# A change to a kernel

A Trainium2 kernel in raw Bass. Each change is traced through the code before it is run; then its result is given, and at the end why.

## The inputs

From the reference program:

~~~python
kernel_name = 'mk_early_fusion_d2_tok_img1024_r4_2ac64b'
~~~

The reference program's inputs, by name, type and shape:

~~~text
x: float32 [32, 3, 224, 224]
txt: float32 [32, 128, 256]
L0_tok_W1: float32 [768, 256]
L0_tok_b1: float32 [256]
L0_tok_W2: float32 [256, 256]
L0_tok_b2: float32 [256]
L0_attn_ema_delta: float32 [256, 16, 1]
L0_attn_ema_alpha: float32 [256, 16, 1]
L0_attn_ema_beta: float32 [256, 16, 1]
L0_attn_ema_gamma: float32 [256, 16]
L0_attn_ema_omega: float32 [256]
L0_attn_ln_w: float32 [256]
L0_attn_ln_b: float32 [256]
L0_attn_Wv: float32 [512, 256]
L0_attn_bv: float32 [512]
L0_attn_Wmx: float32 [1152, 256]
L0_attn_bmx: float32 [1152]
L0_attn_Wh: float32 [256, 512]
L0_attn_bh: float32 [256]
L0_attn_qk_gamma: float32 [2, 128]
L0_attn_qk_beta: float32 [2, 128]
L0_attn_rot_alpha: float32 [1, 128]
L0_attn_rot_beta: float32 [1, 128]
L0_ffn_router_w: float32 [256, 8]
L0_ffn_w1: float32 [8, 256, 256]
L0_ffn_w2: float32 [8, 256, 256]
L0_ffn_shared_gate_up: float32 [256, 512]
L0_ffn_shared_down: float32 [256, 256]
L0_ffn_shared_gate_w: float32 [256, 1]
L1_attn_w_in: float32 [1336, 256]
L1_attn_w_out: float32 [256, 512]
L1_attn_dt_bias: float32 [8]
L1_attn_D: float32 [8]
L1_ffn_theta: float32 [256, 256]
L1_ffn_phi: float32 [256, 256]
L1_ffn_theta_noise: float32 [256, 256]
L1_ffn_phi_noise: float32 [256, 256]
~~~

## The kernel

This version passes the check below. Parts that the changes do not touch are left out, as marked.

~~~python
from contextlib import ExitStack
import numpy as np
# ... lines 3 to 8 stand in the diff
P = 128
IMGS, TOKS, D = 32, 324, 256
PATCHES, TEXT = 196, 128
KC = 768 // P
DC = D // P
HALF = PATCHES // 2
NSTATE = 16
# ... lines 16 to 18 left out
class Stage:
# ... lines 20 to 26 left out
    def sb(self, name, shape, dt=F32):
        return self.ctx.enter_context(self.nc.sbuf_tensor(f"{self.tag}_{name}", shape, dt))
    def ps(self, name, shape):
        return self.ctx.enter_context(self.nc.psum_tensor(f"{self.tag}_{name}", shape, F32))
    def sem(self, name):
        return self.ctx.enter_context(self.nc.semaphore(f"{self.tag}_{name}"))
    def block(self):
        return self.ctx.enter_context(self.nc.Block())
def taps_stage(nc, T, kpad):
    with Stage(nc, "taps") as s:
        par = s.sb("par", [P, 4, DC, NSTATE])
        om = s.sb("om", [P, DC, 1])
        sg = s.sb("sg", [P, 2, DC, NSTATE])
# ... lines 40 to 46 left out
        def _(sp):
            for n, name in enumerate(("delta", "alpha", "beta", "gamma")):
# ... lines 49 to 56 left out
        def _(act):
            act.wait_ge(loaded, 80)
            act.activation(sg[:], par[:, 0:2], ACT.Tanh, scale=0.5).then_inc(tanhs, 1)
        @block.vector
        def _(dve):
# ... lines 62 to 85 left out
def embed_stage(nc, T, h0, xn_t):
    with Stage(nc, "emb") as s:
        w1 = s.sb("w1", [P, KC, D])
        w2 = s.sb("w2", [P, DC, D])
# ... lines 90 to 95 left out
        ht = s.sb("ht", [P, 3, D])
        st, mv = s.sb("st", [P, 3, 6]), s.sb("mv", [P, 3, 2])
# ... lines 98 to 100 left out
        ln = s.sb("ln", [P, 6, 3])
        xn = s.sb("xn", [P, 3, D])
# ... lines 103 to 106 left out
        (weights, patches_in, text_in, hid_done, hid_silu, emb_done, ht_ready, init, stats, aggr, rstd, pool_step,
         normed, tr_done, xnt_ready, h0_out, xnt_out) = [s.sem(n) for n in (
# ... lines 109 to 115 left out
        def _(sp):
            for dst, src in ((w1[:], T["tok_W1"].rearrange("(k p) n -> p k n", p=P)),
# ... lines 118 to 123 left out
                sp.dma_start(dst, src).then_inc(weights, 16)
            sp.wait_ge(init, 4)
            with sp.Fori(0, IMGS) as i:
# ... lines 127 to 130 left out
                sp.dma_start(ht[:, 2, :], T["txt"][i]).then_inc(text_in, 16)
# ... lines 132 to 134 left out
        def _(pe):
# ... lines 136 to 152 left out
            def turn(n):
                pe.wait_ge(normed, 3 * n)
                pe.wait_ge(xnt_ready, 2 * n - 2)
# ... lines 156 to 170 left out
        def _(act):
            act.sem_inc(hid_silu, 2)
            act.sem_inc(xnt_ready, 2)
# ... lines 174 to 176 left out
            def silu(i):
                act.wait_ge(hid_done, i + 2)
                act.wait_ge(emb_done, i + 1)
                for f in range(DC):
                    act.activation(g[:, f, :], hid[:, f, :], ACT.Silu, bias=b1[:, f:f + 1]).then_inc(hid_silu, 1)
            def store_rows(i):
                act.wait_ge(ht_ready, i + 2)
                act.wait_ge(text_in, 16 * i + 16)
                act.dma_start(h0[i, 0:PATCHES, :].rearrange("(j p) d -> p j d", j=2),
                              ht[0:HALF, 0:2, :]).then_inc(h0_out, 16)
                act.dma_start(h0[i, PATCHES:TOKS, :], ht[:, 2, :]).then_inc(h0_out, 16)
            def affine(n):
                act.wait_ge(tr_done, n)
                act.wait_ge(xnt_out, 16 * n - 16)
                for c in range(DC):
                    act.activation(xnt[:, c, :], tr[c][:, 0:TOKS], ACT.Identity, bias=lnb[:, c:c + 1],
                                   scale=lnw[:, c:c + 1]).then_inc(xnt_ready, 1)
                act.wait_ge(xnt_ready, 2 * n)
# ... lines 195 to 205 left out
        def _(dve):
            dve.memset(ht[:], 0.0).then_inc(init, 1)
            dve.memset(neg[:], -0.5).then_inc(init, 1)
            dve.memset(eps[:], EPS).then_inc(init, 1)
            dve.sem_inc(init, 1)
# ... lines 211 to 213 left out
            dve.wait_ge(init, 4)
            with dve.Fori(0, IMGS) as i:
# ... lines 216 to 222 left out
                for j in range(3):
                    dve.bn_stats(st[:, j, :], ht[:, j, :]).then_inc(stats, 1)
# ... lines 225 to 227 left out
                for j in range(3):
                    dve.bn_aggr(mv[:, j, :], st[:, j, :]).then_inc(aggr, 1)
                dve.wait_ge(rstd, i + 2)
                dve.wait_ge(tr_done, i + 1)
                for j in range(3):
                    dve.tensor_scalar(xn[:, j, :], ht[:, j, :], mv[:, j, 0:1], ln[:, 5, j:j + 1],
                                      ALU.subtract, ALU.mult).then_inc(normed, 1)
        @block.gpsimd
        def _(pool):
# ... lines 237 to 240 left out
            pool.wait_ge(init, 4)
            with pool.Fori(0, IMGS) as i:
                pool.wait_ge(aggr, 3 * i + 3)
                pool.wait_ge(normed, 3 * i + 3)
                norm_chain(pool, mv, neg, eps, ln, pool_step, 6 * i).then_inc(rstd, 1)
def norm_chain(pool, mv, neg, eps, ln, step, base):
    var = mv[:, :, 1]
    pool.tensor_tensor(ln[:, 0, :], var, eps[:], ALU.add).then_inc(step, 1)
    pool.wait_ge(step, base + 1)
    pool.tensor_tensor(ln[:, 1, :], ln[:, 0, :], neg[:], ALU.pow).then_inc(step, 1)
    pool.wait_ge(step, base + 2)
    pool.tensor_tensor(ln[:, 2, :], ln[:, 1, :], ln[:, 1, :], ALU.mult).then_inc(step, 1)
    pool.wait_ge(step, base + 3)
    pool.tensor_tensor(ln[:, 3, :], ln[:, 2, :], var, ALU.mult).then_inc(step, 1)
    pool.wait_ge(step, base + 4)
    pool.tensor_tensor(ln[:, 3, :], ln[:, 3, :], eps[:], ALU.add).then_inc(step, 1)
    pool.wait_ge(step, base + 5)
    pool.tensor_tensor(ln[:, 4, :], ln[:, 3, :], neg[:], ALU.pow).then_inc(step, 1)
    pool.wait_ge(step, base + 6)
    return pool.tensor_tensor(ln[:, 5, :], ln[:, 4, :], ln[:, 1, :], ALU.mult)
def ema_stage(nc, T, kpad, xn_t, mx):
    QD = 4
    GQ = GROUPS // QD
    with Stage(nc, "ema") as s:
# ... lines 265 to 274 left out
        def _(sp):
# ... lines 276 to 286 left out
        def _(pool):
            pool.memset(toep[:], 0.0).then_inc(cleared, 1)
        @block.scalar
        def _(act):
# ... lines 291 to 295 left out
            for n, (dh, bc, k) in enumerate(work):
# ... lines 297 to 300 left out
                act.activation(o[:, t % 2].rearrange("p t (k d) -> p k d t", k=8)[:, k],
                               banks[n % 4][0:TC].rearrange("p g (j t) -> p (g j) t", j=4), ACT.Silu).then_inc(silu_done, 1)
        @block.tensor
        def _(pe):
            pe.wait_ge(toep_in, 64)
            for n, (dh, bc, k) in enumerate(work):
# ... lines 307 to 319 left out
EXPERTS = 8
MU, SIGMA = 0.707107, 0.282095
ERF_SCALE = 1.0 / (SIGMA * 2.0 ** 0.5)
COLS = 12
GRP = TOKS // COLS
N = COLS * IMGS
class Chain:
    def __init__(self, eng, sem, base):
        self.eng, self.sem, self.at = eng, sem, base
# ... lines 329 to 332 left out
def mix_stage(nc, T, h0, mx, h2):
    with Stage(nc, "mix") as s:
# ... lines 335 to 342 left out
        rot = s.sb("rot", [P, 4])
        trig = s.sb("trig", [P, 2, IMGS])
# ... lines 345 to 354 stand in the diff
        ebase = s.sb("ebase", [P, 3 * EXPERTS])
        ht, mt = s.sb("ht", [P, 3, D]), s.sb("mt", [P, 3, D])
        st, mv, ln = s.sb("st", [P, 3, 6]), s.sb("mv", [P, 3, 2]), s.sb("ln", [P, 6, 3])
        x1, xn, hx = s.sb("x1", [P, 3, D]), s.sb("xn", [P, 3, D]), s.sb("hx", [P, 3, D])
        mxt, xnt = s.sb("mxt", [P, DC, N]), s.sb("xnt", [P, DC, N])
        zt, rt = s.sb("zt", [P, N]), s.sb("rt", [P, 4, N])
        qt, kt = s.sb("qt", [P, N]), s.sb("kt", [P, N])
# ... lines 362 to 364 left out
        hrt = s.sb("hrt", [P, 4, N])
# ... lines 366 to 369 left out
        xft = s.sb("xft", [P, DC, N])
        lg = s.sb("lg", [P, 3, EXPERTS + 1])
        rs = s.sb("rs", [P, 3, 3])
        ex = s.sb("ex", [P, 2, 3, EXPERTS])
        pr = s.sb("pr", [P, 3, EXPERTS])
        cmp = s.sb("cmp", [P, 2, 3, EXPERTS * EXPERTS])
# ... lines 376 to 383 stand in the diff
        down = s.ps("down", [P, 2, 512])
        names = ("weights init rot_step bias_done ht_in mt_in stats aggr rstd pool_step x1_ready xn_ready hx_ready "
# ... lines 386 to 398 stand in the diff
                 (wv[:], T["wv"].rearrange("(c p) n -> p c n", p=P)),
                 (wzr[:], T["wzr"].rearrange("(c p) n -> p c n", p=P)),
                 (wuh[:], T["wuh"].rearrange("(c p) n -> p c n", p=P)),
# ... lines 402 to 418 stand in the diff
                    sp.dma_start(ht[IMGS * b:IMGS * (b + 1)],
                                 h0.rearrange("t (g j b) d -> g b t j d", j=3, b=4)[n, b]
# ... lines 421 to 424 left out
            sp.wait_ge(h2_out, 64 * GRP + 64)
        @block.tensor
        def _(pe):
            pe.wait_ge(weights, LOADED)
            def turn_in(n):
                pe.wait_ge(mt_in, 16 * n + 16)
                pe.wait_ge(xft_ready, 2 * n + 2)
                pe.wait_ge(hr_ready, 3 * n + 3)
                pe.wait_ge(route_step, NROUTE * n + 1)
                for c in range(DC):
                    for j in range(3):
                        mm = pe.transpose(bank[c][:, j * P:(j + 1) * P], mt[:, j, c * P:(c + 1) * P], ident[:])
                mm.then_inc(mt_turned, 1)
                pe.wait_ge(xn_ready, 3 * n + 3)
                pe.wait_ge(pre_ready, 3 * n + 3)
                for c in range(DC):
                    for j in range(3):
                        mm = pe.transpose(bank[2 + c][:, j * P:(j + 1) * P], xn[:, j, c * P:(c + 1) * P], ident[:])
                mm.then_inc(xn_turned, 1)
            def z_r(n, q):
                if q == 0:
                    pe.wait_ge(mxt_ready, 2 * n + 4)
                if q == 2:
                    pe.wait_ge(xnt_ready, 2 * n + 4)
                if q == 4:
                    pe.wait_ge(zr_silu, 5 * n + 1)
                for c in range(DC):
                    mm = pe.matmul(bank[q % 4][:, 0:N], wzr[:, c, q * P:(q + 1) * P], mxt[:, c, :],
                                   start=c == 0, stop=c == DC - 1)
                mm.then_inc(zr_done, 1)
            def scores(n):
                pe.wait_ge(qk_ready, 2 * n + 4)
                pe.wait_ge(zr_silu, 5 * n + 2)
                for j in range(3):
                    for b in range(4):
                        o = j * P + b * IMGS
                        mm = pe.matmul(bank[1][b * IMGS:(b + 1) * IMGS, j * IMGS:(j + 1) * IMGS],
                                       kt[:, o:o + IMGS], qt[:, o:o + IMGS], start=True, stop=True)
                mm.then_inc(sc_done, 1)
            def values(n):
                pe.wait_ge(zr_silu, 5 * n + 5)
                for j, k in enumerate((0, 2, 3)):
                    for c in range(DC):
                        mm = pe.matmul(bank[k][:, :], xnt[:, c, j * P:(j + 1) * P], wv[:, c, :],
                                       start=c == 0, stop=c == DC - 1)
                    mm.then_inc(v_done, 1)
            def attend(n):
                pe.wait_ge(at_ready, 4 * n + 4)
                pe.wait_ge(v_ready, 3 * n + 6)
                for j, k in enumerate((1, 0, 2)):
                    for f in range(4):
                        mm = pe.matmul(bank[k][:, f * P:(f + 1) * P], v[:, j, f * P:(f + 1) * P], at[:, j, :],
                                       start=True, stop=True)
                    mm.then_inc(av_done, 1)
            def update(n):
                for j, k in enumerate((3, 1, 0)):
                    pe.wait_ge(hr_ready, 3 * n + 6)
                    for c in range(DC):
                        pe.matmul(bank[k][:, :], mxt[:, c, j * P:(j + 1) * P], wuh[:, c, :], start=c == 0, stop=False,
                                  skip_group_check=True)
                    for f in range(4):
                        mm = pe.matmul(bank[k][:, D:], hrt[:, f, j * P:(j + 1) * P], wh[:, f, :],
                                       start=False, stop=f == 3, skip_group_check=True)
                    mm.then_inc(uh_done, 1)
            def turn_out(n):
                pe.wait_ge(xf_ready, 3 * n + 3)
                pe.wait_ge(pre_ready, 3 * n + 6)
                for c, k in enumerate((0, 2)):
# ... lines 493 to 495 left out
            def router(n):
                pe.wait_ge(xft_ready, 2 * n + 4)
                for j in range(3):
                    for c in range(DC):
                        mm = pe.matmul(bank[1][:, 16 * j:16 * j + EXPERTS + 1], xft[:, c, j * P:(j + 1) * P],
                                       wr[:, c, :], start=c == 0, stop=c == DC - 1)
                mm.then_inc(rt_done, 1)
# ... lines 503 to 528 stand in the diff
                for q in range(5):
                    z_r(n, q)
                scores(n)
                values(n)
                attend(n)
# ... lines 534 to 558 stand in the diff
            pe.matmul(bank[0][:, 0:IMGS], rotb[:, :, :].rearrange("p a b -> p (a b)"), rotated[:, 0, :],
                      start=True, stop=True).then_inc(bias_done, 1)
            pe.wait_ge(init, INIT)
            attention(0)
            router(0)
            with pe.Fori(0, GRP - 1) as m:
                body(m, m + 1)
# ... lines 566 to 571 stand in the diff
                act.wait_ge(mt_turned, n + 2)
                act.wait_ge(uh_done, 3 * n + 3)
                for c in range(DC):
                    act.activation(mxt[:, c, :], bank[c][:, 0:N], ACT.Copy).then_inc(mxt_ready, 1)
                act.wait_ge(xn_turned, n + 2)
                act.wait_ge(v_done, 3 * n + 3)
                for c in range(DC):
                    act.activation(xnt[:, c, :], bank[2 + c][:, 0:N], ACT.Identity, bias=lnb[:, c:c + 1],
                                   scale=lnw[:, c:c + 1]).then_inc(xnt_ready, 1)
            def evac_zr(n, q):
# ... lines 582 to 584 left out
                if q == 1:
                    act.wait_ge(hr_ready, 3 * n + 3)
                act.activation(zt[:] if q == 0 else rt[:, q - 1, :], bank[q % 4][:, 0:N], ACT.Silu,
                               bias=bzr[:, q:q + 1]).then_inc(zr_silu, 1)
            def silu_v(n):
                act.wait_ge(av_done, 3 * n + 3)
                for j in range(3):
                    act.wait_ge(vb_ready, 3 * n + j + 1)
                    act.activation(v[:, j, :], v[:, j, :], ACT.Silu).then_inc(v_ready, 1)
            def act_uh(n):
                for j in range(3):
                    act.wait_ge(pre_ready, 3 * n + j + 4)
                    act.activation(uh[:, j, 0:D], uh[:, j, 0:D], ACT.Tanh, scale=0.5).then_inc(uh_act, 1)
                    act.activation(uh[:, j, D:], uh[:, j, D:], ACT.Silu).then_inc(uh_act, 1)
            def evac_out(n):
# ... lines 600 to 605 stand in the diff
                act.activation(gate[:], lg[:, :, EXPERTS:], ACT.Tanh,
# ... lines 607 to 615 stand in the diff
                    act.dma_start(h2.rearrange("t (g j b) d -> g b t j d", j=3, b=4)[m, b],
                                  acc[IMGS * b:IMGS * (b + 1)]).then_inc(h2_out, 16)
            def attention(n):
                evac_in(n)
                for q in range(5):
                    evac_zr(n, q)
                silu_v(n)
                act_uh(n)
                evac_out(n)
# ... lines 625 to 645 stand in the diff
            attention(0)
            with act.Fori(0, GRP - 1) as m:
                body(m, m + 1)
            for e in range(9):
                silu_e(GRP - 1, e)
            store(GRP - 1)
# ... lines 652 to 661 stand in the diff
            pool.memset(eps[:], EPS).then_inc(init, 1)
            pool.memset(ebase[:], float(np.float32(np.e))).then_inc(init, 1)
            pool.memset(at[:], 0.0).then_inc(init, 1)
            pool.sem_inc(init, 1)
            pool.wait_ge(init, INIT)
            def rsqrt1(n):
                pool.wait_ge(aggr, 3 * n + 3)
                pool.wait_ge(hx_ready, n + 1)
# ... lines 670 to 678 stand in the diff
                pool.tensor_tensor(ln2[:, 1, :], ln2[:, 0, :], neg[:], ALU.pow).then_inc(rstd2, 1)
            def exps(n):
                pool.wait_ge(route_step, NROUTE * n + 4)
                pool.tensor_tensor(ex[:, 1].rearrange("p j e -> p (j e)"), ebase[:],
# ... lines 683 to 695 stand in the diff
            one(dve.scalar_tensor_tensor(rotated[:, 0, :], trig[:, 0, :], rot[:, 0:1], rotated[:, 1, :],
                                         ALU.mult, ALU.add))
            one(dve.tensor_scalar(rotated[:, 1, :], trig[:, 1, :], rot[:, 3:4], None, ALU.mult))
            one(dve.scalar_tensor_tensor(rotated[:, 2, :], trig[:, 0, :], rot[:, 2:3], rotated[:, 1, :],
                                         ALU.mult, ALU.add))
            one(dve.tensor_copy(rotb[:], rotated[:, 2:3, :].broadcast_to([P, 4, IMGS])))
            one(dve.tensor_tensor(buh[:, D:], buh[:, D:], bh[:], ALU.add))
            dve.wait_ge(bias_done, 1)
            dve.tensor_scalar(biasc[:, 0, :], bank[0][:, 0:IMGS], ERF_SCALE, -MU * ERF_SCALE,
# ... lines 705 to 711 stand in the diff
                dve.wait_ge(rstd, n + 1)
                dve.wait_ge(stats, 3 * n + 3)
# ... lines 714 to 728 stand in the diff
                dve.wait_ge(zr_silu, 5 * n + 1)
                dve.wait_ge(sc_done, n + 1)
                dve.tensor_scalar(qt[:], zt[:], qk[:, 0:1], qk[:, 2:3], ALU.mult, ALU.add).then_inc(qk_ready, 1)
                dve.tensor_scalar(kt[:], zt[:], qk[:, 1:2], qk[:, 3:4], ALU.mult, ALU.add).then_inc(qk_ready, 1)
            def erf(n):
# ... lines 734 to 751 left out
                dve.wait_ge(av_done, 3 * n + 3)
# ... lines 753 to 757 left out
            def bias_v(n):
                dve.wait_ge(av_done, 3 * n + 3)
                for j, k in enumerate((0, 2, 3)):
                    dve.wait_ge(v_done, 3 * n + j + 4)
                    dve.tensor_tensor(v[:, j, :], bank[k][:, :], bv[:], ALU.add).then_inc(vb_ready, 1)
            def times_r(n):
                dve.wait_ge(uh_done, 3 * n + 3)
                for j, k in enumerate((1, 0, 2)):
                    dve.wait_ge(av_done, 3 * n + j + 4)
                    dve.tensor_tensor(hrt[:, :, j * P:(j + 1) * P], bank[k][:, :].rearrange("p (f l) -> p f l", f=4),
                                      rt[:, :, j * P:(j + 1) * P], ALU.mult).then_inc(hr_ready, 1)
            def bias_uh(n):
                dve.wait_ge(h1_ready, n + 1)
                for j, k in enumerate((3, 1, 0)):
                    dve.wait_ge(uh_done, 3 * n + j + 4)
                    dve.tensor_tensor(uh[:, j, :], bank[k][:, :], buh[:], ALU.add).then_inc(pre_ready, 1)
            def combine(n):
                dve.wait_ge(uh_act, 6 * n + 12)
                dve.wait_ge(sum_done, 27 * n + 3)
                u, c = uh[:, :, 0:D], uh[:, :, D:]
                step = Chain(dve, comb_step, 2 * n)
# ... lines 779 to 785 stand in the diff
                dve.wait_ge(stats2, 3 * n + 3)
# ... lines 787 to 792 stand in the diff
                    dve.tensor_scalar(xf[:, j, :], h1[:, j, :], mv2[:, j, 0:1], ln2[:, 1, j:j + 1],
                                      ALU.subtract, ALU.mult).then_inc(xf_ready, 1)
            def route(n):
                dve.wait_ge(rt_done, n + 1)
                step = Chain(dve, route_step, NROUTE * n + 1)
                E3 = [P, 3, EXPERTS]
                dve.wait_ge(gate_tanh, n + 1)
                step(dve.tensor_copy(lg[:], bank[1][:, 0:48].rearrange("p (j x) -> p j x", j=3)[:, :, 0:EXPERTS + 1]))
                step(dve.tensor_reduce(rs[:, 0, :], lg[:, :, 0:EXPERTS], AX.X, ALU.max))
                step(dve.tensor_tensor(ex[:, 0], lg[:, :, 0:EXPERTS], rs[:, 0, :].unsqueeze(2).broadcast_to(E3), ALU.subtract))
                dve.wait_ge(exp_done, n + 2)
# ... lines 804 to 806 left out
                EE = [P, 3, EXPERTS, EXPERTS]
                other = pr[:].unsqueeze(2).broadcast_to(EE)
                own = pr[:].unsqueeze(3).broadcast_to(EE)
                gt, eq = (cmp[:, k].rearrange("p j (a b) -> p j a b", a=EXPERTS) for k in range(2))
                dve.tensor_tensor(gt, other, own, ALU.is_gt)
                step(dve.tensor_tensor(eq, other, own, ALU.is_equal))
                step(dve.tensor_tensor(cmp[:, 1], cmp[:, 1], lower[:].broadcast_to([P, 3, EXPERTS * EXPERTS]), ALU.mult))
                step(dve.tensor_tensor(cmp[:, 0], cmp[:, 0], cmp[:, 1], ALU.add))
                step(dve.tensor_reduce(rank[:], gt, AX.X, ALU.add))
                dve.wait_ge(sum_done, 27 * n + 27)
                step(dve.scalar_tensor_tensor(comb[:, :, 0:EXPERTS], rank[:], 1.5, pr[:], ALU.is_lt, ALU.mult))
                dve.wait_ge(gate_tanh, n + 2)
                dve.tensor_scalar(comb[:, :, EXPERTS:], gate[:], 0.5, 0.5, ALU.mult, ALU.add).then_inc(comb_ready, 1)
            def add_expert(m, e):
                dve.wait_ge(down_done, 9 * m + e + 2)
                if e == 0:
                    dve.wait_ge(comb_ready, m + 2)
                    dve.wait_ge(h2_out, 64 * m + 64)
                else:
                    dve.wait_ge(sum_done, 27 * m + 3 * e + 27)
                for j in range(3):
                    dve.scalar_tensor_tensor(acc[:, j, :], down[:, j // 2, (j % 2) * D:(j % 2 + 1) * D],
                                             comb[:, j, e:e + 1], (h1 if e == 0 else acc)[:, j, :],
                                             ALU.mult, ALU.add).then_inc(sum_done, 1)
# ... lines 831 to 870 stand in the diff
HEADS, HD, R = 8, 64, 32
INNER = HEADS * HD
# ... lines 873 to 879 left out
PREP = "tA0 tA1 gates ang x0 x1 x2 dd Csh Bsh d0 d1 d2 d3 lt Ga Gb C B z0 z1 z2".split()
AHEAD = ((2,), (3,), (4, 5), (6,), (7,), (), (), (), ())
TAIL = "og0 og1 og2 og3 wo0 wo1 wo2 xe0 xe1 re0 re1 re2".split()
# ... lines 883 to 885 left out
        self.sem, self.per = stage.sem(name), per
# ... lines 887 to 889 left out
    def before(self, n, k=None):
# ... lines 891 to 900 left out
def scan_stage(nc, T, h2, lam_d, out):
    with Stage(nc, "scan") as s:
# ... lines 903 to 915 left out
        ht, res = s.sb("ht", [TC, 3, D]), s.sb("res", [TC, 3, D])
        st, mv, ln = s.sb("st", [TC, 3, 6]), s.sb("mv", [TC, 3, 2]), s.sb("ln", [TC, 2, 3])
        xn, xnt = s.sb("xn", [TC, 3, D]), s.sb("xnt", [P, DC, TOKS])
# ... lines 919 to 957 left out
        S = {k: Signal(s, k, per) for k, per in sigs.items()}
        weights, init, ffs = s.sem("weights"), s.sem("init"), s.sem("ffs")
        block = s.block()
        INIT = 7
# ... lines 962 to 965 left out
        def before(eng, name, n, k=None):
# ... lines 967 to 971 left out
        def was_read(eng, ring, n, name):
            _, _, read, k = ring.at(name)
            eng.wait_ge(read.sem, read.now(n, k))
        def read_before(eng, ring, n, name):
            _, _, read, k = ring.at(name)
            eng.wait_ge(read.sem, read.before(n, k))
        def used_before(eng, ring, n, name):
            _, full, _, k = ring.at(name)
# ... lines 980 to 1002 left out
        def _(sp):
            for dst, src in loads:
                sp.dma_start(dst, src).then_inc(weights, 16)
            def load(n):
                before(sp, "xn_ready", n)
                sp.dma_start(ht[:], h2[n].rearrange("(j p) d -> p j d", p=TC)).then_inc(S["ht_in"].sem, 16)
# ... lines 1009 to 1027 left out
            def body(n, i, t, f):
                if t is not None:
                    load_res(t)
                if n is not None:
                    load(n)
                if f is not None:
                    store(f)
                if n is not None:
                    shift(n)
                    spread(n)
            sp.wait_ge(init, INIT)
# ... lines 1039 to 1041 left out
        def _(pe):
            pe.wait_ge(weights, LOADED)
            pe.wait_ge(init, INIT)
            pe.wait_ge(ffs, 5)
            def fill(ring, n, name, matmuls, after=()):
                bank, full, read, k = ring.at(name)
                latest = {read: k - 1}
                for piece in after:
                    _, _, other, m = ring.at(piece)
# ... lines 1051 to 1108 left out
            def scores(i, h):
                if h == 0:
                    was_read(pe, prep, i, "C")
                    was_read(pe, prep, i, "B")
                wait(pe, "a_done", 8 * i + 8 + h)
                r = slice(64 * (h % 2), 64 * (h % 2) + 64)
                for j in range(3):
                    o = 0 if j < 2 else WIDTHS[1]
                    mm = pe.matmul(rot[0:TC, min(j, 1), o:o + WIDTHS[j]], kr[r, h // 2, j * TC:(j + 1) * TC],
                                   qr[r, h // 2, j * TC:], start=True, stop=True)
                mm.then_inc(S["rot_done"].sem, 1)
# ... lines 1120 to 1158 left out
            def body(n, i, t, f):
# ... lines 1160 to 1219 left out
        def _(act):
            act.wait_ge(ffs, 4)
            act.activation(ff[:, 0], ff[:, 2], ACT.Sin, scale=TURN).then_inc(ffs, 1)
            act.wait_ge(init, INIT)
            def copy_turned(n, c):
                bank, read = filled(act, prep, n, f"tA{c}")
                act.activation(xnt[:, c, :], bank[:, 0:TOKS], ACT.Copy).then_inc(read, 1)
# ... lines 1227 to 1241 left out
            def copy_x(n, j):
# ... lines 1243 to 1247 left out
                act.activation(x[:, j, :], bank[0:TC, :], ACT.Copy).then_inc(read, 1)
            def copy_shared(n, name, dst):
                bank, read = filled(act, prep, n, name)
                act.activation(dst[:], bank[0:NSH, 0:TOKS], ACT.Copy).then_inc(read, 1)
            def copy_g(n, name, o, w):
                bank, read = filled(act, prep, n, name)
                before(act, "a_done", n)
                act.activation(gsh[:, o:o + w], bank[0:TC, 0:w], ACT.Copy).then_inc(read, 1)
# ... lines 1256 to 1261 left out
            def silu_z(n, j):
                before(act, "og_ready", n, j + 1)
                bank, read = filled(act, prep, n, f"z{j}")
                act.activation(zs[:, j, :], bank[0:TC, :], ACT.Silu).then_inc(read, 1)
# ... lines 1266 to 1274 left out
            def copy_tail(t, name, dst):
                bank, read = filled(act, tail, t, name)
                act.activation(dst, bank[:, 0:TOKS], ACT.Copy).then_inc(read, 1)
# ... lines 1278 to 1285 left out
            def body(n, i, t, f):
# ... lines 1287 to 1337 left out
        def _(pool):
            for sig in Signal.every:
                pool.sem_inc(sig.sem, sig.per)
            pool.memset(neg[:], -0.5).then_inc(init, 1)
            pool.memset(eps[:], EPS).then_inc(init, 1)
            pool.memset(ones[:], 1.0).then_inc(init, 1)
            pool.memset(xs[:], 0.0).then_inc(init, 1)
            pool.sem_inc(init, 1)
            pool.wait_ge(init, INIT)
# ... lines 1347 to 1373 left out
            def body(n, i, t, f):
                if n is not None:
                    rsqrt(n, "aggr", "xn_ready", mv, ln, "rs_step", "rstd")
                if t is not None:
                    rsqrt(t, "aggr2", "xe_ready", mv2, ln2, "rs_step2", "rstd2")
                if n is not None:
                    beta_x(n)
                    gamma_x(n)
                    d_x(n)
            run(pool, body)
        @block.vector
        def _(dve):
# ... lines 1386 to 1392 left out
            dve.sem_inc(init, 2)
            dve.wait_ge(init, INIT)
            def stats_of(n, src, st_, mv_, stats, aggr, rstd):
                before(dve, rstd, n)
                for j in range(3):
                    dve.bn_stats(st_[:, j, :], src[:, j, :]).then_inc(S[stats].sem, 1)
# ... lines 1399 to 1402 left out
            def norm(n, src, dst, mv_, ln_, rstd, ready):
                now(dve, rstd, n)
                for j in range(3):
                    dve.tensor_scalar(dst[:, j, :], src[:, j, :], mv_[:, j, 0:1], ln_[:, 1, j:j + 1],
                                      ALU.subtract, ALU.mult).then_inc(S[ready].sem, 1)
            def gates(n):
                before(dve, "al_exp", n)
                before(dve, "gate_tanh", n)
                bank, _ = filled(dve, prep, n, "gates")
                step = Chain(dve, S["g_step"].sem, NG * n + NG)
                gv = bank[0:TC, 0:72].rearrange("p (j g) -> p j g", g=24)
                _, _, read, _ = prep.at("gates")
# ... lines 1415 to 1419 left out
            def softplus(n):
                a, _, w, b, r, s_, s2, p = (gx[:, k] for k in range(8))
# ... lines 1422 to 1453 left out
            def angle(n, q):
# ... lines 1455 to 1459 left out
                bank, _ = filled(dve, prep, n, f"d{q}")
# ... lines 1461 to 1465 left out
            def reduce_angles(n):
                now(dve, "turns", n)
                dve.tensor_scalar(th[:, 1], th[:, 0], ROUND, ROUND, ALU.add, ALU.subtract).then_inc(S["r_step"].sem, 1)
                now(dve, "r_step", n)
                dve.tensor_tensor(th[:, 2], th[:, 0], th[:, 1], ALU.subtract).then_inc(S["angles"].sem, 1)
            def copy_lam(n):
                bank, _ = filled(dve, prep, n, "lt")
# ... lines 1473 to 1520 left out
            def residual(t, j):
# ... lines 1522 to 1524 left out
                bank, _ = filled(dve, tail, t, f"wo{j}")
# ... lines 1526 to 1536 left out
            def body(n, i, t, f):
# ... lines 1538 to 1610 left out
    T = {"patches": x.transpose(0, 2, 1, 3).reshape(IMGS, P, KC * PATCHES), "txt": a["txt"],
         "tok_W1": a["L0_tok_W1"], "tok_b1": cols(a["L0_tok_b1"]), "tok_W2": a["L0_tok_W2"], "tok_b2": a["L0_tok_b2"],
         "delta": a["L0_attn_ema_delta"][:, :, 0], "alpha": a["L0_attn_ema_alpha"][:, :, 0],
         "beta": a["L0_attn_ema_beta"][:, :, 0], "gamma": a["L0_attn_ema_gamma"], "omega": cols(a["L0_attn_ema_omega"]),
         "ln_w": cols(a["L0_attn_ln_w"]), "ln_b": cols(a["L0_attn_ln_b"]), "ident": np.eye(P, dtype=np.float32)}
# ... lines 1616 to 1655 left out
    T = {k: nc.dram_tensor(f"in_{k}", v.shape, mybir.dt.from_np(v.dtype), kind="ExternalInput").ap()
         for k, v in arrays.items()}
# ... lines 1658 to 1661 left out
~~~

## The check

Each version is built for the chip and then run in the instruction-level simulator with its race detector on. The run must end, and the outputs must be finite and agree with the reference within bounds. A version can fail by a data race, a semaphore race, a deadlock, NaN or inf, wrong values, a read of memory that it has not written, or a refusal by the build. The simulator fills memory that was never written with NaN and refuses most reads of bytes that still belong to an earlier tile. The race detector takes semaphore waits and drains, with what follows from them, as order. Queue order serves between TensorE's matmuls and transposes, except in the row-tile case below; on another engine it does not order a compute instruction's write after an earlier compute instruction's read, whatever the distance. It also counts as data races, when nothing orders them, two engines on one PSUM bank and 32-partition quadrant, reads included; two matmuls from different row tiles of one tiling mode into one bank and quadrant; and two Pool instructions in which different Q7 cores both read or both write the same 16 partitions, the cores being counted from each operand's start partition. A wait on an engine's compute instruction covers its earlier compute instructions. Most reads of SBUF or PSUM bytes last written under another tensor's name are refused, padding included.

## Change 1, to the kernel above

~~~diff
--- before.py
+++ after.py
@@ -3,6 +3,7 @@
 import concourse.bass as bass
 from concourse import mybir
 F32 = mybir.dt.float32
+F32R = mybir.dt.float32r
 ALU = mybir.AluOpType
 ACT = mybir.ActivationFunctionType
 AX = mybir.AxisListType
@@ -345,10 +346,9 @@
         rotated = s.sb("rotated", [P, 3, IMGS])
         rotb = s.sb("rotb", [P, 4, IMGS])
         biasc = s.sb("biasc", [P, 1, IMGS])
-        w1 = s.sb("w1", [P, EXPERTS, DC, D])
-        w2 = s.sb("w2", [P, EXPERTS, DC, D])
-        wgu = s.sb("wgu", [P, DC, 2 * D])
-        wsd = s.sb("wsd", [P, DC, D])
+        w1 = s.sb("w1", [P, 2, EXPERTS + 2, DC, D], F32R)
+        w2 = s.sb("w2", [P, 2, EXPERTS + 1, DC, D], F32R)
+        raw = s.sb("raw", [P, 2, 2, DC, D])
         wr = s.sb("wr", [P, DC, EXPERTS + 1])
         lower = s.sb("lower", [P, 1, EXPERTS * EXPERTS])
         neg, eps, hold = s.sb("neg", [P, 3]), s.sb("eps", [P, 3]), s.sb("hold", [P, 1])
@@ -376,8 +376,10 @@
         rank = s.sb("rank", [P, 3, EXPERTS])
         gate = s.sb("gate", [P, 3, 1])
         comb = s.sb("comb", [P, 3, EXPERTS + 1])
+        xfr = s.sb("xfr", [P, 2, DC, N], F32R)
         he = s.sb("he", [P, DC, N])
-        sg, hs = s.sb("sg", [P, DC, N]), s.sb("hs", [P, DC, N])
+        her = s.sb("her", [P, 2, 2, DC, N], F32R)
+        sg = s.sb("sg", [P, DC, N])
         acc = s.sb("acc", [P, 3, D])
         bank = [s.ps(f"bank{k}", [P, 512]) for k in range(4)]
         up = s.ps("up", [P, DC, 512])
@@ -386,13 +388,14 @@
                  "mt_turned xn_turned mxt_ready xnt_ready zr_done zr_silu qk_ready sc_done erf_step at_ready v_done "
                  "vb_ready v_ready av_done hr_ready uh_done pre_ready uh_act comb_step h1_ready stats2 aggr2 rstd2 "
                  "pool_step2 xf_ready xft_done xft_ready rt_done gate_tanh route_step exp_done comb_ready up_done "
-                 "eh_silu sh_mult down_done sum_done h2_out").split()
+                 "eh_silu sh_mult down_done sum_done h2_out raw_high raw_used xft_high xft_low he_high he_low sh_high").split()
         (weights, init, rot_step, bias_done, ht_in, mt_in, stats, aggr, rstd, pool_step, x1_ready, xn_ready, hx_ready,
          mt_turned, xn_turned, mxt_ready, xnt_ready, zr_done, zr_silu, qk_ready, sc_done, erf_step, at_ready, v_done,
          vb_ready, v_ready, av_done, hr_ready, uh_done, pre_ready, uh_act, comb_step, h1_ready, stats2, aggr2, rstd2,
          pool_step2, xf_ready, xft_done, xft_ready, rt_done, gate_tanh, route_step, exp_done, comb_ready, up_done,
-         eh_silu, sh_mult, down_done, sum_done, h2_out) = [s.sem(x) for x in names]
+         eh_silu, sh_mult, down_done, sum_done, h2_out, raw_high, raw_used, xft_high, xft_low, he_high, he_low, sh_high) = [s.sem(x) for x in names]
         block = s.block()
+        raw_in = [s.sem(f"raw_in{k}") for k in range(2)]
         NERF, NROUTE = 16, 11
         INIT = 7
         loads = [(ident[:], T["ident"]), (lnw[:], T["ln_w"]), (lnb[:], T["ln_b"]),
@@ -402,17 +405,23 @@
                  (wh[:], T["wh"].rearrange("(c p) n -> p c n", p=P)),
                  (bv[:], T["bv"].broadcast_to([P, 512])), (buh[:], T["buh"].broadcast_to([P, 512])),
                  (bh[:], T["bh"].broadcast_to([P, D])), (bzr[:], T["bzr"]), (qk[:], T["qk"]), (rot[:], T["rot"]),
-                 (trig[:], T["trig"]), (w1[:], T["w1"].rearrange("e (c p) n -> p e c n", p=P)),
-                 (w2[:], T["w2"].rearrange("e (c p) n -> p e c n", p=P)),
-                 (wgu[:], T["wgu"].rearrange("(c p) n -> p c n", p=P)),
-                 (wsd[:], T["wsd"].rearrange("(c p) n -> p c n", p=P)),
+                 (trig[:], T["trig"]),
                  (wr[:], T["wr"].rearrange("(c p) n -> p c n", p=P)),
                  (lower[:, 0, :], T["lower"].broadcast_to([P, EXPERTS * EXPERTS]))]
         LOADED = 16 * len(loads)
+        pairs = [(w, e, 2, T[name][e:e + 2].rearrange("e (c p) n -> p e c n", p=P))
+                 for w, name in ((w1, "w1"), (w2, "w2")) for e in range(0, EXPERTS, 2)]
+        pairs += [(w1, EXPERTS, 2, T["wgu"].rearrange("(c p) (e n) -> p e c n", p=P, e=2)),
+                  (w2, EXPERTS, 1, T["wsd"].rearrange("(c p) (e n) -> p e c n", p=P, e=1))]
+        PARTS = ((1, 0), (0, 1), (0, 0))
         @block.sync
         def _(sp):
             for dst, src in loads:
                 sp.dma_start(dst, src).then_inc(weights, 16)
+            for k, (_, _, count, src) in enumerate(pairs):
+                if k >= 2:
+                    sp.wait_ge(raw_used, k - 1)
+                sp.dma_start(raw[:, k % 2, 0:count], src).then_inc(raw_in[k % 2], 16)
             with sp.Fori(0, GRP) as n:
                 sp.wait_ge(hx_ready, n + 1)
                 for b in range(4):
@@ -503,26 +512,24 @@
             def up_proj(m, e):
                 if e == 0:
                     pe.wait_ge(sh_mult, m + 1)
-                    pe.wait_ge(xft_ready, 2 * m + 4)
+                    pe.wait_ge(xft_low, m + 2)
                 else:
                     pe.wait_ge(eh_silu, 9 * m + e)
                 for f in range(DC):
                     for c in range(DC):
-                        w = w1[:, e, c, f * P:(f + 1) * P] if e < EXPERTS else \
-                            wgu[:, c, (e - EXPERTS) * D + f * P:(e - EXPERTS) * D + (f + 1) * P]
-                        mm = pe.matmul(up[:, f, 0:N], w, xft[:, c, :], start=c == 0, stop=c == DC - 1)
+                        for a, b in PARTS:
+                            mm = pe.matmul(up[:, f, 0:N], w1[:, a, e, c, f * P:(f + 1) * P], xfr[:, b, c, :],
+                                           start=(a, c) == (1, 0), stop=(a, b, c) == (0, 0, DC - 1))
                 mm.then_inc(up_done, 1)
             def down_proj(m, e):
-                if e < EXPERTS:
-                    pe.wait_ge(eh_silu, 9 * m + e + 1)
-                else:
-                    pe.wait_ge(sh_mult, m + 2)
+                pe.wait_ge(he_low, 9 * m + e + 2)
                 pe.wait_ge(sum_done, 27 * m + 3 * e + 27)
-                src, w = (he, w2[:, e]) if e < EXPERTS else (hs, wsd)
                 for j in range(3):
                     for f in range(DC):
-                        mm = pe.matmul(down[:, j // 2, (j % 2) * D:(j % 2 + 1) * D], src[:, f, j * P:(j + 1) * P],
-                                       w[:, f, :], start=f == 0, stop=f == DC - 1)
+                        for a, b in PARTS:
+                            mm = pe.matmul(down[:, j // 2, (j % 2) * D:(j % 2 + 1) * D],
+                                           her[:, e % 2, b, f, j * P:(j + 1) * P], w2[:, a, e, f, :],
+                                           start=(a, f) == (1, 0), stop=(a, b, f) == (0, 0, DC - 1))
                 mm.then_inc(down_done, 1)
             def attention(n):
                 turn_in(n)
@@ -534,25 +541,21 @@
                 update(n)
                 turn_out(n)
             def body(m, n):
-                def both(e, *between):
-                    up_proj(m, e)
-                    if n is not None:
-                        for f in between:
-                            f()
+                between = {}
+                if n is not None:
+                    between = {0: (lambda: turn_in(n),), 1: (lambda: z_r(n, 0), lambda: z_r(n, 1), lambda: z_r(n, 2)),
+                               2: (lambda: z_r(n, 3), lambda: z_r(n, 4), lambda: scores(n)), 3: (lambda: values(n),),
+                               4: (lambda: attend(n),), 5: (lambda: update(n),)}
+                up_proj(m, 0)
+                for e in range(EXPERTS):
+                    for part in between.get(e, ()):
+                        part()
+                    up_proj(m, e + 1)
                     down_proj(m, e)
-                both(0)
-                both(1, lambda: turn_in(n))
-                both(2, lambda: z_r(n, 0), lambda: z_r(n, 1), lambda: z_r(n, 2))
-                both(3, lambda: z_r(n, 3), lambda: z_r(n, 4), lambda: scores(n))
-                both(4, lambda: values(n))
-                both(5, lambda: attend(n))
-                both(6, lambda: update(n))
-                both(7)
-                up_proj(m, 8)
-                up_proj(m, 9)
+                up_proj(m, EXPERTS + 1)
                 if n is not None:
                     turn_out(n)
-                down_proj(m, 8)
+                down_proj(m, EXPERTS)
                 if n is not None:
                     router(n)
             pe.wait_ge(rot_step, 6)
@@ -566,6 +569,9 @@
             body(GRP - 1, None)
         @block.scalar
         def _(act):
+            for k, (w, e, count, _) in enumerate(pairs):
+                act.wait_ge(raw_in[k % 2], 16 * (k // 2) + 16)
+                act.activation(w[:, 0, e:e + count], raw[:, k % 2, 0:count], ACT.Copy).then_inc(raw_high, 1)
             act.wait_ge(weights, LOADED)
             act.wait_ge(init, INIT)
             def evac_in(n):
@@ -600,6 +606,8 @@
                 act.wait_ge(xft_done, n + 2)
                 for c, k in enumerate((0, 2)):
                     act.activation(xft[:, c, :], bank[k][:, 0:N], ACT.Copy).then_inc(xft_ready, 1)
+                act.wait_ge(xft_ready, 2 * n + 4)
+                act.activation(xfr[:, 0], xft[:], ACT.Copy).then_inc(xft_high, 1)
             def tanh_gate(n):
                 act.wait_ge(route_step, NROUTE * n + 2)
                 act.wait_ge(comb_ready, n + 1)
@@ -607,9 +615,15 @@
                                scale=0.5).then_inc(gate_tanh, 1)
             def silu_e(m, e):
                 act.wait_ge(up_done, 10 * m + e + 1)
-                if e < EXPERTS:
-                    act.wait_ge(down_done, 9 * m + e + 1)
-                act.activation((he if e < EXPERTS else sg)[:], up[:, :, 0:N], ACT.Silu).then_inc(eh_silu, 1)
+                if e == EXPERTS:
+                    act.wait_ge(sh_mult, m + 1)
+                    act.activation(sg[:], up[:, :, 0:N], ACT.Silu).then_inc(eh_silu, 1)
+                    return
+                act.wait_ge(he_low, 9 * m + e + 1)
+                act.activation(he[:], up[:, :, 0:N], ACT.Silu).then_inc(eh_silu, 1)
+                act.wait_ge(eh_silu, 9 * m + e + 1)
+                act.wait_ge(down_done, 9 * m + (2, 1)[e] if e < 2 else 9 * m + e + 1)
+                act.activation(her[:, e % 2, 0], he[:], ACT.Copy).then_inc(he_high, 1)
             def store(m):
                 act.wait_ge(sum_done, 27 * m + 54)
                 for b in range(4):
@@ -625,21 +639,20 @@
                 tanh_gate(n)
             def body(m, n):
                 silu_e(m, 0)
+                evac_in(n)
                 silu_e(m, 1)
-                evac_in(n)
-                silu_e(m, 2)
                 for q in range(3):
                     evac_zr(n, q)
-                silu_e(m, 3)
+                silu_e(m, 2)
                 for q in range(3, 5):
                     evac_zr(n, q)
+                silu_e(m, 3)
+                silu_v(n)
                 silu_e(m, 4)
-                silu_v(n)
                 silu_e(m, 5)
-                silu_e(m, 6)
                 act_uh(n)
-                silu_e(m, 7)
-                silu_e(m, 8)
+                for e in range(6, EXPERTS + 1):
+                    silu_e(m, e)
                 evac_out(n)
                 tanh_gate(n)
                 store(m)
@@ -652,10 +665,10 @@
         @block.gpsimd
         def _(pool):
             for sem, credit in ((hx_ready, 1), (mt_turned, 1), (xn_turned, 1), (uh_done, 3), (v_done, 3), (qk_ready, 2),
-                                (hr_ready, 3), (av_done, 3), (comb_ready, 1), (down_done, 1), (h1_ready, 1),
+                                (hr_ready, 3), (av_done, 3), (comb_ready, 1), (down_done, 2), (he_low, 1), (xft_low, 1), (h1_ready, 1),
                                 (xft_done, 1), (rstd, 1), (rstd2, 1), (xft_ready, 2), (pre_ready, 3), (gate_tanh, 1),
                                 (route_step, 1), (sc_done, 1), (v_ready, 3), (uh_act, 6), (sum_done, 27), (sh_mult, 1),
-                                (h2_out, 64), (xn_ready, 0), (mxt_ready, 2), (xnt_ready, 2), (exp_done, 1)):
+                                (h2_out, 64), (mxt_ready, 2), (xnt_ready, 2), (exp_done, 1)):
                 if credit:
                     pool.sem_inc(sem, credit)
             pool.memset(neg[:], -0.5).then_inc(init, 1)
@@ -670,9 +683,7 @@
                 norm_chain(pool, mv, neg, eps, ln, pool_step, 6 * n).then_inc(rstd, 1)
             def rsqrt2(n):
                 pool.wait_ge(aggr2, 3 * n + 3)
-                if isinstance(n, int):
-                    pool.wait_ge(init, INIT)
-                else:
+                if not isinstance(n, int) or n > 0:
                     pool.wait_ge(xf_ready, 3 * n)
                 pool.tensor_tensor(ln2[:, 0, :], mv2[:, :, 1], eps[:], ALU.add).then_inc(pool_step2, 1)
                 pool.wait_ge(pool_step2, n + 1)
@@ -683,13 +694,20 @@
                                    ex[:, 0].rearrange("p j e -> p (j e)"), ALU.pow).then_inc(exp_done, 1)
             rsqrt1(0)
             rsqrt2(0)
+            rsqrt1(1)
             exps(0)
-            with pool.Fori(1, GRP) as n:
-                rsqrt1(n)
+            with pool.Fori(1, GRP - 1) as n:
                 rsqrt2(n)
+                rsqrt1(n + 1)
                 exps(n)
+            rsqrt2(GRP - 1)
+            exps(GRP - 1)
         @block.vector
         def _(dve):
+            for k, (w, e, count, _) in enumerate(pairs):
+                dve.wait_ge(raw_high, k + 1)
+                dve.tensor_tensor(w[:, 1, e:e + count], raw[:, k % 2, 0:count], w[:, 0, e:e + count], ALU.subtract
+                                  ).then_inc(raw_used, 1)
             dve.wait_ge(weights, LOADED)
             one = Chain(dve, rot_step, 0)
             one(dve.tensor_scalar(rotated[:, 1, :], trig[:, 1, :], rot[:, 1:2], None, ALU.mult))
@@ -705,7 +723,7 @@
                               ALU.mult, ALU.add).then_inc(init, 1)
             dve.sem_inc(init, 1)
             dve.wait_ge(init, INIT)
-            def norm_in(n):
+            def stats_in(n):
                 dve.wait_ge(ht_in, 64 * n + 64)
                 for j in range(3):
                     dve.bn_stats(st[:, j, :], ht[:, j, :]).then_inc(stats, 1)
@@ -714,15 +732,17 @@
                 dve.memset(hold[:], 0.0)
                 for j in range(3):
                     dve.bn_aggr(mv[:, j, :], st[:, j, :]).then_inc(aggr, 1)
+            def norm_twice(n):
                 dve.wait_ge(rstd, n + 2)
+                dve.wait_ge(xn_turned, n + 1)
+                for j in range(3):
+                    dve.tensor_scalar(xn[:, j, :], ht[:, j, :], mv[:, j, 0:1], ln[:, 5, j:j + 1],
+                                      ALU.subtract, ALU.mult).then_inc(xn_ready, 1)
+            def norm_once(n):
                 dve.wait_ge(h1_ready, n + 1)
                 for j in range(3):
                     dve.tensor_scalar(x1[:, j, :], ht[:, j, :], mv[:, j, 0:1], ln[:, 1, j:j + 1],
                                       ALU.subtract, ALU.mult).then_inc(x1_ready, 1)
-                dve.wait_ge(xn_turned, n + 1)
-                for j in range(3):
-                    dve.tensor_scalar(xn[:, j, :], ht[:, j, :], mv[:, j, 0:1], ln[:, 5, j:j + 1],
-                                      ALU.subtract, ALU.mult).then_inc(xn_ready, 1)
                 dve.wait_ge(x1_ready, 3 * n + 3)
                 dve.tensor_tensor(hx[:], ht[:], x1[:], ALU.add).then_inc(hx_ready, 1)
             def make_qk(n):
@@ -779,7 +799,7 @@
                 step(dve.tensor_tensor(c, c, x1[:], ALU.subtract))
                 step(dve.scalar_tensor_tensor(c, u, 1.0, c, ALU.add, ALU.mult))
                 dve.scalar_tensor_tensor(h1[:], c, 0.5, hx[:], ALU.mult, ALU.add).then_inc(h1_ready, 1)
-            def norm_out(n):
+            def stats_out(n):
                 dve.wait_ge(h1_ready, n + 2)
                 for j in range(3):
                     dve.bn_stats(st2[:, j, :], h1[:, j, :]).then_inc(stats2, 1)
@@ -787,6 +807,7 @@
                 dve.memset(hold[:], 0.0)
                 for j in range(3):
                     dve.bn_aggr(mv2[:, j, :], st2[:, j, :]).then_inc(aggr2, 1)
+            def norm_out(n):
                 dve.wait_ge(rstd2, n + 2)
                 dve.wait_ge(xft_done, n + 1)
                 for j in range(3):
@@ -831,40 +852,73 @@
             def gate_shared(m):
                 dve.wait_ge(up_done, 10 * m + 10)
                 dve.wait_ge(eh_silu, 9 * m + 9)
-                dve.tensor_tensor(hs[:], sg[:], up[:, :, 0:N], ALU.mult).then_inc(sh_mult, 1)
+                dve.wait_ge(he_low, 9 * m + 9)
+                dve.tensor_tensor(he[:], sg[:], up[:, :, 0:N], ALU.mult).then_inc(sh_mult, 1)
+                dve.wait_ge(sh_mult, m + 2)
+                dve.wait_ge(down_done, 9 * m + 9)
+                dve.tensor_copy(her[:, 0, 0], he[:]).then_inc(sh_high, 1)
+                dve.wait_ge(sh_high, m + 1)
+                dve.tensor_tensor(her[:, 0, 1], he[:], her[:, 0, 0], ALU.subtract).then_inc(he_low, 1)
+            def low_e(m, e):
+                dve.wait_ge(he_high, 8 * m + e + 1)
+                dve.tensor_tensor(her[:, e % 2, 1], he[:], her[:, e % 2, 0], ALU.subtract).then_inc(he_low, 1)
+            def low_xft(n):
+                dve.wait_ge(xft_high, n + 1)
+                dve.tensor_tensor(xfr[:, 1], xft[:], xfr[:, 0], ALU.subtract).then_inc(xft_low, 1)
             def attention(n):
-                norm_in(n)
+                stats_in(n)
+                norm_twice(n)
+                norm_once(n)
                 make_qk(n)
                 erf(n)
                 bias_v(n)
                 times_r(n)
                 bias_uh(n)
                 combine(n)
+                stats_out(n)
                 norm_out(n)
+                stats_in(n + 1)
+                low_xft(n)
                 route(n)
-            def body(m, n):
-                norm_in(n)
-                for e in range(3):
-                    add_expert(m, e)
+            def body(m, n, after):
+                norm_twice(n)
+                low_e(m, 0)
+                norm_once(n)
+                low_e(m, 1)
+                add_expert(m, 0)
                 make_qk(n)
-                add_expert(m, 3)
+                low_e(m, 2)
+                add_expert(m, 1)
+                low_e(m, 3)
+                add_expert(m, 2)
                 erf(n)
                 bias_v(n)
+                low_e(m, 4)
+                add_expert(m, 3)
+                times_r(n)
+                low_e(m, 5)
                 add_expert(m, 4)
-                times_r(n)
+                bias_uh(n)
+                low_e(m, 6)
                 add_expert(m, 5)
-                bias_uh(n)
+                low_e(m, 7)
+                combine(n)
                 add_expert(m, 6)
-                combine(n)
+                stats_out(n)
                 norm_out(n)
                 add_expert(m, 7)
                 gate_shared(m)
+                if after is not None:
+                    stats_in(after)
                 add_expert(m, 8)
+                low_xft(n)
                 route(n)
             attention(0)
-            with dve.Fori(0, GRP - 1) as m:
-                body(m, m + 1)
+            with dve.Fori(0, GRP - 2) as m:
+                body(m, m + 1, m + 2)
+            body(GRP - 2, GRP - 1, None)
             for e in range(EXPERTS):
+                low_e(GRP - 1, e)
                 add_expert(GRP - 1, e)
             gate_shared(GRP - 1)
             add_expert(GRP - 1, EXPERTS)
~~~

### Trace

1. Hunks in diff order.
 - `F32R` is defined.
 - Weights: `w1`, `w2` get a high/low axis in F32R, `wgu`/`wsd` fold into slots 8 and 9 (w1) and 8 (w2), and `raw` is a two-slot staging buffer.
 - New `xfr` and `her` (two slots); `hs` removed.
 - Semaphores `raw_high raw_used xft_high xft_low he_high he_low sh_high` and `raw_in0/1`.
 - Loads: weights go through `pairs`.
 - PE: `up_proj`/`down_proj` run three products; `body` issues up e+1 before down e.
 - ACT: fills the high parts, `evac_out` makes `xfr[:, 0]`, `silu_e` makes `her[..., 0]`, body reordered.
 - Pool: credits change (`(down_done, 2)`, was 1); `rsqrt1` moves one trip ahead.
 - DVE: fills the low parts, `norm_in` and `norm_out` split, `low_e`, `low_xft`, `gate_shared` rewritten, body reordered.

2. Space. Old weights: 16384+16384+4096+2048 = 38912 B per partition. New: w1 40960, w2 36864, raw 8192. Also xfr 6144, her 12288, minus hs 3072. Growth is 62464 B. The total cannot be formed because several allocation lines are left out. The printed tensors leave room under the roughly 208 KiB the Trainium skill's SBUF page gives, so no refusal is shown. PSUM remains 4 + 2 + 2 banks = 8.

3. Is `raw` reused too early? Pair 2 waits `raw_used >= 1`, which is DVE's subtraction of pair 0. That subtraction waited `raw_high >= 1`, so ACT had also read pair 0. Pair 9 waits 8, meaning pair 7 is done. ACT waits `raw_in[k % 2]` for 16, 16, 32, 32, and each slot has its own semaphore, so no partial fills mix. The slot is safe.

4. Do the weights reach PE in order? The first `up_proj(0, 0)` waits `xft_low >= 2`: one credit plus `low_xft(0)`. That DVE instruction follows every DVE subtraction, and those waited for ACT's copies. Writers output F32R from ACT and DVE, both legal to SBUF. wgu's `(e n)` split at e=2 puts columns 0:256 in slot 8 and 256:512 in slot 9, matching the old slices. Closed by `pe.wait_ge(xft_low, m + 2)`.

5. Accumulation. For c=0 the order is (1,0) with start, (0,1), (0,0). For c=1 it is (1,0), (0,1), (0,0) with stop. One start and one stop per group. In `down`, j=0 finishes before j=1 starts in the same bank, so the clearing of written bits harms no open group.

6. `up` reuse. `up_proj(m, 0)` waits `sh_mult >= m+1`, the earlier `gate_shared`. For e=1..9 the wait `eh_silu >= 9m+e` is `silu_e(e-1)`. Readers finish before the overwrite.

7. `he` and `her`. `silu_e(e)` waits `he_low >= 9m+e+1`, which with credit 1 is `low_e(e-1)`, so `he` is free. For `her` slot e%2 the last reader is `down_proj(e-2)`. With credit 2 its count is 2+9m+e-1 = 9m+e+1, exactly the wait for e>=2. For e=0 the reader is the previous trip's down 8, count 9m+2. For e=1 it is down 7, count 9m+1. Both match `(2, 1)[e]`. `gate_shared` waits 9m+9, which is down 6. All these new waits take credit 2 as the base.

8. Who else waits on `down_done`? `add_expert` is printed in the kernel and no hunk touches it: `dve.wait_ge(down_done, 9 * m + e + 2)`. With the old credit 1, down e brings the count to 1+9m+e+1 = 9m+e+2, an exact match. With credit 2, down e brings it to 9m+e+3, so the wait now ends when down e-1 is finished. For m=0, e=0 the threshold 2 is met by the credits alone. For m=0, e=1 it is 3, met by down 0. For m=26, e=8 it is 244, while down 8 brings 245.

9. Does another wait order down e before `add_expert(e)`? At e=0 DVE has passed `low_e(m, 0)`, `norm_once(n)` and `low_e(m, 1)`. `low_e(1)` waits `he_high` of `silu_e(1)`, which needs `up_done` for up 1. PE issues up 1 before down 0, so that chain ends before down 0. `comb_ready >= m+2` comes from DVE itself, and `h2_out >= 64m+64` comes from the prior store or the credit. None follows down 0.

10. At e=1, `low_e(m, 2)` follows `silu_e(2)`, whose `down_done` wait 9m+3 is down 0 again, and up 2 precedes down 1. `sum_done >= 27m+30` is DVE's own adds. So down 1 is unordered too. The epilogue pairs `low_e(26, e)` with `add_expert(26, e)` directly; `low_e(e)` is what down e waits on, so the add runs beside the matmuls.

11. What does that access do? `add_expert` reads `down[:, j // 2, ...]` while PE may be writing the same banks on all quadrants. The Trainium skill's PSUM page makes such a pair on one bank and quadrant a collision. In the other direction, `down_proj` waits `sum_done >= 27m+3e+27`, which orders it only after the adds of e-1. No order exists between down e's writes and the adds of e. In the first trip timing may let down 0 land, since `silu_e(1)`, its copy and `low_e(1)` take several operations, so an unwritten read is possible but not certain.

12. Remaining places. Cycles: `turn_in(1)` needs `xn_ready` from `norm_twice`, issued before `low_e(0)`. `scores` needs `make_qk`, before `low_e(2)`; `attend` needs `bias_v`, before `low_e(4)`; `update` needs `times_r`, before `low_e(5)`. ACT follows the same order. No cycle appears. Pool `rsqrt1(n+1)` needs `stats_in(n+1)`, which DVE issues before `route(n)`, and the last trip stops at 26.

13. Weighing. The unshifted `down_done` wait fails on every schedule as a missing order; wrong or unwritten values from it depend on timing. The forecast is a data race between PE's `down` writes and DVE's `add_expert` reads, met in the first pipelined trip.

Verdict before the run: it fails with a data race (chance of passing: 4 in 100).

### Result

The version failed with a data race.

~~~text
PsumBankConflict: PSUM bank conflict (core 0): DVE READ(mix_down) and the earlier PE WRITE(mix_down) both use PSUM bank 6, partitions 0-31, and nothing orders them: the earlier instruction is PE instruction #1027 and engine DVE is only synchronized with PE instructions through #1015.
Prior Instruction I-1137 :  PE Matmult out=[dt.float32@mix_down_set+256:[[1024, 128], [1, 256]]] in=[dt.float32r@mix_w2_set+256:[[9216, 128], [1, 256]], dt.float32r@mix_her_set+512:[[3072, 128], [1, 128]]] start_tensor_calc=False stop_tensor_calc=True tile_size=(128, 128) tile_position=(0, 0) 
Current Instruction I-2556 : DVE TensorScalarPtr wait:S[mix_h2_out]>=R[DVE_tmp_2553] out=[dt.float32@mix_acc_set:[[768, 128], [1, 256]]] in=[dt.float32@mix_down_set:[[1024, 128], [1, 256]], dt.float32@mix_comb_set:[[27, 128], [1, 1]], dt.float32@mix_h1_set:[[768, 128], [1, 256]]] op0=AluOpType.mult reverse0=False op1=AluOpType.add reverse1=False apply_transpose=False is_tensor_scalar_addr=False is_scalar_tensor_tensor=True is_tensor_tensor_scan=False negate_second_output=False  update:S[mix_sum_done]++1
~~~

## Trying a fix

Steps 8 to 11 found it. The message's current DVE instruction, which carries the wait on `mix_h2_out`, is `add_expert` at e=0. PE #1027 closes the j=1 group of down 0; twelve matmuls earlier, #1015 ends up 1. Credit 2 makes the unshifted `down_done` threshold one short.

~~~diff
--- before.py
+++ after.py
@@ -840,5 +840,5 @@
                 dve.tensor_scalar(comb[:, :, EXPERTS:], gate[:], 0.5, 0.5, ALU.mult, ALU.add).then_inc(comb_ready, 1)
             def add_expert(m, e):
-                dve.wait_ge(down_done, 9 * m + e + 2)
+                dve.wait_ge(down_done, 9 * m + e + 3)
                 if e == 0:
                     dve.wait_ge(comb_ready, m + 2)
~~~

With credit 2, down e brings the count to 9m+e+3, so each add now follows its own matmuls, epilogue included: 245 at m=26, e=8 is reached exactly. The other `down_done` waits already count from 2. The stricter wait could close a cycle, but down e needs only `low_e(e)` and the adds of e-1, both issued earlier on DVE. The remaining risk is a fault in the reordered bodies or left-out lines that this one hid. Chance of passing: 88 in 100.

The patched version passed the check.

The run confirms that the shifted threshold removes the race and closes no cycle; the patched version was not run on a chip. It cures the fault and gives up no intended part of the change: up e+1 still precedes down e, and the credit of 2 stays. The forecast's "needs only `low_e(e)`" is too narrow: down 8 takes `he_low` from `gate_shared`, and each down e also stands behind up e+1 on PE. That #1015 ends up 1 is likely, not shown.

## Why change 1 failed

A wait for at least a count means a given instruction only together with the semaphore's initial credit. This comes from the code's arithmetic: with credit 1, `9 * m + e + 2` stood for down e exactly and protected the read of `down`. On a chip, the Trainium skill's PSUM page makes a PE write beside a VectorE read of one bank and quadrant a collision, so wrong results could follow (not run).

The trace in hindsight. The forecast was right. Step 8 decided it by recounting `add_expert`'s wait against credit 2, and step 9 by showing that `low_e(m, 1)` reaches only up 1. The result settles step 11's doubt for this run: the check reported an unordered bank access, not an unwritten read. The message does not name step 10's later experts and epilogue; the patched version shifts their waits too. Step 2 could form no total, because allocation lines are left out; the message shows that the build accepted the kernel.

To carry over. When a change alters a semaphore's initial credit, recount every wait on that semaphore, those outside the diff included, and check which producer instruction each threshold now stands for.
